# Gated linear recurrence with layer norms and a top-4 mixture of experts

A Trainium2 kernel in raw Bass, and a series of changes to it. Each change is traced through the code, then its result is given.

The kernel first walks 4096 tokens in `NSTEP` = 8 steps of 512: the tensor engine forms decay and input products, the scalar engine applies sigmoid and bias, the vector engine scans and normalises, and gpsimd supplies residuals, reciprocal deviations and the low halves of a two-part fp16 copy of the rows. Gate logits made along the way select four of eight experts per token, and gpsimd scatters the rows into `xs` by expert. Feed-forward blocks of 256 rows run after the walk: ten shared-expert blocks, the routed blocks under run-time trip counts, and six more shared blocks. The sync queue loads `rows`, the tensor engine transposes and multiplies, the scalar and vector engines gate, and expert results go through `eo` to be gathered and summed into `y`. Explicit counting semaphores order everything across engines and DMAs.

## The inputs

The reference program's inputs, by name, type and shape:

~~~text
L0_attn_x: float32 [2, 2048, 256]
L0_attn_Wd: float32 [256, 256]
L0_attn_bd: float32 [256]
L0_attn_Wi: float32 [256, 256]
L0_attn_bi: float32 [256]
L0_attn_gamma: float32 [256]
L0_attn_beta: float32 [256]
L0_ffn_Wg: float32 [8, 256]
L0_ffn_routing_bias: float32 [8]
L0_ffn_W1: float32 [8, 682, 256]
L0_ffn_W2: float32 [8, 682, 256]
L0_ffn_W3: float32 [8, 256, 682]
L0_ffn_Ws1: float32 [682, 256]
L0_ffn_Ws2: float32 [682, 256]
L0_ffn_Ws3: float32 [256, 682]
~~~

## The kernel

This version passes the check below. Parts that the changes do not touch are left out, as marked.

~~~python
from contextlib import ExitStack
import numpy as np
import concourse.bass as bass
from concourse import mybir
P = 128
ALU = mybir.AluOpType
ACT = mybir.ActivationFunctionType
F32 = mybir.dt.float32
F16 = mybir.dt.float16
U32 = mybir.dt.uint32
AX_X = mybir.AxisListType.X
I32 = mybir.dt.int32
LN_EPS = 1e-5
TT = 512
JT = TT // P
TB = 256
JB = TB // P
XS = 16.0
WS = 64.0
def dims(H, D):
    full = H // P
    rem = H - full * P
    return full, rem, D // P
class Tally:
    def __init__(self, eng, sem, per_turn=0, turn=0, base=0):
        self.eng, self.sem, self.base, self.n = eng, sem, base + turn * per_turn, 0
    def add(self, ins):
        self.n += 1
        return ins.then_inc(self.sem, 1)
    def wait(self):
        self.eng.wait_ge(self.sem, self.base + self.n)
def build(nc, xT, x_tok, small, wpack, out):
    E1 = wpack.shape[0]
    E = E1 - 1
    K = 4
    N, D = x_tok.shape
    B = 2
    H = 682
    FC, REM, KD = dims(H, D)
    NC = FC + 1
    NT = N // P
    NSTEP = N // TT
    AHEAD = 3
    NS = N // TB
    S1 = 10
    S2 = NS - S1
    EXTRA = [0, 1, 2, 3, 3, 1]
    NR = K * N // TB + E
    MW = KD * (2 * FC + 1) * P
    DW = NC * D
    HVS = 4
    SLOTS = 3
    GS = 4
    R2 = 64
    BIG = 32768.0
    OG, OB, OR, OC, OGW = 0, D, 2 * D, 2 * D + E, 2 * D + E + 4
    OW = OGW + KD * E
    SM = OW + 2 * KD * D
    assert small.shape[1] == SM and KD == 2 and B == 2 and NR * TB < BIG
    assert len(EXTRA) == S2 and sum(EXTRA) == S1
    xs = nc.dram_tensor("xs", [NR * TB, 2 * D], F16, kind="Internal").ap()
    eo = nc.dram_tensor("eo", [NR * TB, D], F32, kind="Internal").ap()
    ctx = ExitStack()
    with ctx:
        def sb(name, shape, dt):
            return ctx.enter_context(nc.sbuf_tensor(name, shape, dt))
        def sem(name):
            return ctx.enter_context(nc.semaphore(name))
        sm = sb("sm", [P, SM], F32)
        ident = sb("ident", [P, P], F32)
        tri = sb("tri", [P, P], F16)
        ones = sb("ones", [P, P], F16)
        zeros = sb("zeros", [P, D], F32)
        y = sb("y", [P, NT, D], F32)
        y_hl = sb("y_hl", [P, NT, 2, D], F16)
        work = sb("work", [P, 15, KD * TT], F32)
        def kt(n):
            return work[:, n, :].rearrange("p (k t) -> p k t", k=KD)
        def jd(n):
            return work[:, n, :].rearrange("p (j d) -> p j d", j=JT)
        xt, dec, inj, st, u, zr, yb = ([v(2 * n + b) for b in range(B)]
                                       for n, v in enumerate((kt, kt, kt, kt, jd, jd, jd)))
        yT = kt(14)
        hot = work[:, 10, :]
        hot2 = work[:, 11, :]
        SETW = (MW + DW) // (KD * TT) + 1
        assert 2 * SETW <= 10
        ident_h = sb("ident_h", [P, P], F16)
        neg_half = sb("neg_half", [P, JT], F32)
        carry = sb("carry", [P, B, KD], F32)
        stat = sb("stat", [P, 8, 6], F32)
        mv1 = [sb(f"mv1{b}", [P, JT, 2], F32) for b in range(B)]
# ... lines 93 to 104 left out
        mask = sb("mask", [P, NT, E], F32)
        mask_h = sb("mask_h", [P, NT, E], F16)
        seg = sb("seg", [P, E, NT], F32)
        tot = sb("tot", [P, E, NT], F32)
# ... lines 109 to 118 left out
        pad_at = sb("pad_at", [P, E, JB], U32)
        stage = sb("stage", [P, MW + DW], F32)
        wshared = sb("wshared", [P, 2 * (MW + DW)], F16)
        def weight_set(flat):
            return (flat[:, 0:2 * MW].rearrange("p (s n) -> p s n", s=2),
                    flat[:, 2 * MW:2 * (MW + DW)].rearrange("p (s n) -> p s n", s=2))
        wa, w3 = zip(*[weight_set(f) for f in
                       [work[:, w * SETW:(w + 1) * SETW, :].rearrange("p n f -> p (n f)").bitcast(F16)
                        for w in range(2)] + [wshared]])
        SH = 2
        rows = sb("rows", [P, JB, 2 * D], F16)
        xb = sb("xb", [P, 2, KD, TB], F16)
        sil = sb("sil", [P, SLOTS, TB], F32)
        g32 = sb("g32", [P, SLOTS, TB], F32)
        g_hi = sb("g_hi", [P, NC, TB], F16)
        g_lo = sb("g_lo", [P, FC, TB], F16)
        eb = sb("eb", [P, JB, D], F32)
        back = [sb(f"back{q}", [P, D], F32) for q in range(GS)]
# ... lines 137 to 140 left out
        psA = ctx.enter_context(nc.psum_tensor("psA", [P, 4, 512], F32))
        psB = ctx.enter_context(nc.psum_tensor("psB", [P, 2, 512], F32))
        psC = ctx.enter_context(nc.psum_tensor("psC", [P, 2, 512], F32))
        PO = 0
# ... lines 145 to 149 left out
        s_id = sem("s_id")
        s_const = sem("s_const")
        s_pool = sem("s_pool")
        s_pool2 = sem("s_pool2")
# ... lines 154 to 173 left out
        s_gate = sem("s_gate")
        s_gev = sem("s_gev")
        s_e4 = sem("s_e4")
        s_exp = sem("s_exp")
# ... lines 178 to 188 left out
        s_rows = sem("s_rows")
        s_fill = sem("s_fill")
        s_xtr = sem("s_xtr")
        s_x = sem("s_x")
# ... lines 193 to 211 left out
        bi = sm[:, OC + 2:OC + 4]
        wg = sm[:, OGW:OGW + KD * E]
        wdi = sm[:, OW:OW + 2 * KD * D].rearrange("p (w k e) -> p w k e", w=2, k=KD)
        NCONST = 13
        steps = range(NSTEP)
        def tok(s):
            return (s % B) * (N // B) + s // B * TT
        def counted(eng, sem_, value):
            eng.wait_ge(sem_, value)
            eng.sem_inc(s_passed, 1)
        def one(ap, t):
            return ap[:, bass.ds(t, 1), :].rearrange("p a d -> p (a d)")
        def block_range(eng, e):
            n = eng.value_load(blocks[0:1, 0, bass.ds(e, 1)], min_val=1, max_val=NS)
            return n, eng.value_load(blocks[0:1, 1, bass.ds(e, 1)], min_val=0, max_val=NR)
        FINISH = [[S1 + i] + list(range(sum(EXTRA[:i]), sum(EXTRA[:i + 1]))) for i in range(S2)]
        def experts(eng, run):
            with eng.Fori(0, E // 2) as p:
                for u_ in range(2):
                    e = 2 * p + u_
                    run(e, u_, *block_range(eng, e))
        def all_blocks(eng):
            n, before = block_range(eng, E - 1)
            return eng.snap(before + n)
        @block.sync
        def _(sp):
            sp.dma_start(sm[:, :], small).then_inc(s_small, 16)
            FB = NR * TB // P // NSTEP
            fill = eo.rearrange("(i n p) d -> i p n d", i=NSTEP, p=P)
            def load_turned(s):
                if s >= B:
                    sp.wait_ge(s_mm, 4 * (s - B) + 4)
                sp.dma_start(xt[s % B], xT[:, :, tok(s):tok(s) + TT]).then_inc(s_xt[s % B], 16)
            load_turned(0)
            for s in steps:
                if s + 1 < NSTEP:
                    load_turned(s + 1)
                if s >= B:
                    sp.wait_ge(s_r, s - B + 1)
                    sp.wait_ge(s_hl, s - B + 1)
                sp.dma_start(u[s % B], x_tok[tok(s):tok(s) + TT, :].rearrange("(j p) d -> p j d", p=P))\
                    .then_inc(s_xtok[s % B], 16)
                if s == 0:
                    sp.wait_ge(s_const, NCONST)
                if s > 1:
                    sp.wait_ge(s_fill, 16 * (s - 1))
                if s:
                    sp.dma_start(fill[s - 1], zeros[:, :].unsqueeze(1).to_broadcast([P, FB, D])).then_inc(s_fill, 16)
            sp.wait_ge(s_fill, 16 * (NSTEP - 1))
            sp.dma_start(fill[NSTEP - 1], zeros[:, :].unsqueeze(1).to_broadcast([P, FB, D])).then_inc(s_fill, 16)
            def load_shared(b, i):
                if not isinstance(b, int) or b > 0:
                    sp.wait_ge(s_xtr, b)
                sp.dma_start(rows[:, :, :], y_hl[:, bass.ds(JB * i, JB), :, :].rearrange("p j s d -> p j (s d)"))\
                    .then_inc(s_rows, 16)
            sp.wait_ge(s_hl, NSTEP)
            load_shared(0, 0)
            with sp.Fori(1, S1) as i:
                load_shared(i, i)
            sp.wait_ge(s_blocks, 1)
            sp.wait_ge(s_pads, 16 * E * JB)
            for e in range(E):
                if e < K:
                    sp.wait_ge(s_scat[e], 16 * NT)
                n, before = block_range(sp, e)
                with sp.Fori(0, n) as i:
                    b = nc.s_assert_within(sp.snap(before + i), 0, NR - 1)
                    sp.wait_ge(s_xtr, S1 + b)
                    sp.dma_start(rows[:, :, :], xs[bass.ds(b * TB, TB), :].rearrange("(j p) d -> p j d", p=P))\
                        .then_inc(s_rows, 16)
            r = all_blocks(sp)
            with sp.Fori(S1, NS) as i:
                load_shared(r + i, i)
        @block.gpsimd
        def _(pool):
            pool.memset(ident[:, :], 0.0).then_inc(s_id, 1)
            pool.memset(tri[:, :], 1.0).then_inc(s_id, 1)
            pool.memset(ident_h[:, :], 0.0).then_inc(s_id, 1)
            pool.memset(seg[:, :, :], 1.0).then_inc(s_id, 1)
            pool.wait_ge(s_id, 4)
            pool.affine_select(out=ident[:, :], in_=ident[:, :], compare_op=ALU.not_equal, fill=1.0, base=0,
                               pattern=[[-1, P]], channel_multiplier=1).then_inc(s_const, 1)
            pool.affine_select(out=ident_h[:, :], in_=ident_h[:, :], compare_op=ALU.not_equal, fill=1.0, base=0,
                               pattern=[[-1, P]], channel_multiplier=1).then_inc(s_const, 1)
            pool.affine_select(out=tri[:, :], in_=tri[:, :], compare_op=ALU.is_gt, fill=0.0, base=0,
                               pattern=[[1, P]], channel_multiplier=-1).then_inc(s_const, 1)
            pool.memset(seg[:, :, 0:1], 0.0).then_inc(s_const, 1)
            pool.memset(ones[:, :], 1.0).then_inc(s_const, 1)
            pool.memset(one8[:, :], 1.0).then_inc(s_const, 1)
            pool.memset(zeros[:, :], 0.0).then_inc(s_const, 1)
            pool.memset(neg_half[:, :], -0.5).then_inc(s_const, 1)
            pool.memset(carry[:, :, :], 0.0).then_inc(s_const, 1)
            pool.memset(g_hi[:, :, :], 0.0).then_inc(s_const, 1)
            pool.memset(w3[SH][:, 1, FC * D:DW], 0.0).then_inc(s_const, 1)
            pool.iota(iota_e[:, :], pattern=[[1, E]], base=0, channel_multiplier=0,
                      allow_small_or_imprecise_dtypes=True).then_inc(s_const, 1)
            pool.iota(iota_r[:, :], pattern=[[P, JB]], base=0, channel_multiplier=1,
                      allow_small_or_imprecise_dtypes=True).then_inc(s_const, 1)
            pool.sem_inc(s_of, 1)
            pool.sem_inc(s_g32, HVS)
            pool.sem_inc(s_g, SLOTS)
            pool.sem_inc(s_eo, 16)
            pool.wait_ge(s_small, 16)
            pool.wait_ge(s_const, NCONST)
            t = Tally(pool, s_pool)
            def rstd(mv, rs, mv_sem, s, rs_sem):
                pool.wait_ge(mv_sem, s + 1)
                t.add(pool.tensor_scalar(ve[:, :], mv[:, :, 1], 1.0, LN_EPS, ALU.mult, ALU.add))
                t.wait()
                t.add(pool.tensor_tensor(rs[:, :], ve[:, :], neg_half[:, :], ALU.pow))
                t.wait()
                pool.sem_inc(rs_sem, 1)
            def residual(s):
                b = s % B
                pool.wait_ge(s_xtok[b], 16 * (s // B) + 16)
                t.add(pool.tensor_scalar(u[b], u[b], 2.0, 1.0, ALU.mult, ALU.mult))
                t.wait()
                pool.tensor_tensor(u[b], u[b], beta.unsqueeze(1).to_broadcast([P, JT, D]), ALU.add).then_inc(s_u, 1)
            def low_rows(s):
                b = s % B
                g0 = tok(s) // P
                pool.wait_ge(s_hi, s + 1)
                t.add(pool.tensor_scalar(u[b], yb[b], XS, 1.0, ALU.mult, ALU.mult))
                t.wait()
                pool.tensor_tensor(y_hl[:, g0:g0 + JT, 1, :], u[b], y_hl[:, g0:g0 + JT, 0, :], ALU.subtract)\
                    .then_inc(s_hl, 1)
            residual(0)
            for s in steps:
# ... lines 340 to 343 left out
                rstd(mv2[b], rs2[b], s_mv2, s, s_rs2)
                if s + 1 < NSTEP:
                    residual(s + 1)
            low_rows(NSTEP - 1)
            MP = MW // 4
            pieces = [(a * MP, MP) for a in range(4)]
            def fetch(n):
                pool.dma_start(stage[:, :], wpack[n]).then_inc(s_stage, 16)
            def convert(n, w):
                pool.wait_ge(s_stage, 16 * n + 16)
                t = Tally(pool, s_pool2, 12, n)
                for a, m in pieces + [(MW, DW)]:
                    hi = wa[w][:, 0, a:a + m] if a < MW else w3[w][:, 0, :]
                    t.add(pool.tensor_scalar(hi, stage[:, a:a + m], WS, 1.0, ALU.mult, ALU.mult))
                    t.add(pool.tensor_scalar(stage[:, a:a + m], stage[:, a:a + m], WS, 1.0, ALU.mult, ALU.mult))
                t.wait()
                for a, m in pieces:
                    pool.tensor_tensor(wa[w][:, 1, a:a + m], stage[:, a:a + m], wa[w][:, 0, a:a + m], ALU.subtract)
                a, m = MW, FC * D
                t.add(pool.tensor_tensor(w3[w][:, 1, 0:m], stage[:, a:a + m], w3[w][:, 0, 0:m], ALU.subtract))
                t.add(pool.tensor_tensor(w3[w][0:R2, 1, m:DW], stage[0:R2, a + m:a + DW], w3[w][0:R2, 0, m:DW],
                                         ALU.subtract))
                t.wait()
                assert t.n == 12
                pool.sem_inc(s_wset, 1)
            fetch(0)
            convert(0, SH)
            fetch(1)
            pool.wait_ge(s_mm, 4 * NSTEP)
            pool.wait_ge(s_st, 2 * NSTEP)
            pool.wait_ge(s_r, NSTEP)
            pool.wait_ge(s_hl, NSTEP)
            for w in range(2):
                last = pool.memset(w3[w][:, 1, FC * D:DW], 0.0)
            last.then_inc(s_const, 1)
            pool.wait_ge(s_const, NCONST + 1)
            convert(1, 0)
            fetch(2)
            pool.wait_ge(s_place, 1)
            for k in range(K):
                for n in range(NT):
                    pool.indirect_dma_start(
                        out=xs, out_offset=bass.IndirectOffsetOnAxis(ap=place[:, k, n:n + 1], axis=0),
                        in_=y_hl[:, n, :, :].rearrange("p s d -> p (s d)"), in_offset=None).then_inc(s_scat[k], 16)
                if k == 0:
                    pool.wait_ge(s_padat, 1)
                    for e in range(E):
                        for j in range(JB):
                            pool.indirect_dma_start(
                                out=xs, out_offset=bass.IndirectOffsetOnAxis(ap=pad_at[:, e, j:j + 1], axis=0),
                                in_=zeros[:, :].bitcast(F16), in_offset=None, bounds_check=NR * TB - 1, oob_is_err=False)\
                                .then_inc(s_pads, 16)
                if k == 1:
                    convert(2, 1)
                    fetch(3)
            pool.wait_ge(s_blocks, 1)
            def after(e):
                n, before = block_range(pool, e)
                return pool.snap(before + n)
            t3 = Tally(pool, s_pool3)
            turn = [0]
            def gather(k, n):
                q = turn[0] % GS
                if turn[0] >= GS:
                    pool.wait_ge(s_sum, turn[0] - GS + 1)
                pool.indirect_dma_start(
                    out=back[q][:, :], out_offset=None, in_=eo,
                    in_offset=bass.IndirectOffsetOnAxis(ap=place[:, k, n:n + 1], axis=0)).then_inc(s_back[q], 16)
                turn[0] += 1
            def add_rows(k, n, m):
                q = m % GS
                pool.wait_ge(s_back[q], 16 * (m // GS + 1))
                t3.add(pool.tensor_scalar(back[q][:, :], back[q][:, :], wk[:, n, k:k + 1], 1.0, ALU.mult, ALU.mult))
                t3.wait()
                pool.tensor_tensor(y[:, n, :], y[:, n, :], back[q][:, :], ALU.add).then_inc(s_sum, 1)
            def combine(k):
                order = list(range(NT)) if k < K - 1 else [n for pairs in FINISH for q in pairs
                                                           for n in range(q * JB, (q + 1) * JB)]
                for a, n in enumerate(order):
                    gather(k, n)
                    if a >= GS - 1:
                        add_rows(k, order[a - GS + 1], turn[0] - GS)
                for a in range(NT - GS + 1, NT):
                    add_rows(k, order[a], turn[0] - NT + a)
# ... lines 428 to 439 left out
        def _(act):
            act.wait_ge(s_small, 16)
            def acts(s):
                b = s % B
                if s >= B:
                    act.wait_ge(s_scan, 2 * (s - B) + 2)
                for m in range(KD):
                    act.wait_ge(s_mm, 4 * s + 2 * m + 1)
                    act.activation(dec[b][:, m, :], psA[:, 2 * m, :], ACT.Sigmoid, bias=bd[:, m:m + 1])\
                        .then_inc(s_mmfree, 1)
                    act.wait_ge(s_mm, 4 * s + 2 * m + 2)
                    act.activation(inj[b][:, m, :], psA[:, 2 * m + 1, :], ACT.Identity, bias=bi[:, m:m + 1])\
                        .then_inc(s_mmfree, 1)
            def copies(s):
                b = s % B
                g0 = tok(s) // P
                act.wait_ge(s_yb, s + 1)
                act.activation(y_hl[:, g0:g0 + JT, 0, :], yb[b], ACT.Copy, scale=XS).then_inc(s_hi, 1)
                act.wait_ge(s_yt, s + 1)
                act.activation(yT, psC[:, :, :], ACT.Copy).then_inc(s_yT, 1)
                act.activation(y[:, g0:g0 + JT, :], yb[b], ACT.Copy).then_inc(s_ycopy, 1)
            for s in range(AHEAD):
                acts(s)
            for s in steps:
                if s:
                    copies(s - 1)
                if s + AHEAD < NSTEP:
                    acts(s + AHEAD)
            copies(NSTEP - 1)
            act.wait_ge(s_e4, 1)
            act.activation(ex[:, :, :], ex[:, :, :], ACT.Exp).then_inc(s_exp, 1)
            act.activation(sil[:, 0, 0:2], bd, ACT.Silu).then_inc(s_act, 1)
            act.wait_ge(s_act, 1)
            def ffn_block(g, mid=None):
                def silu(c):
                    act.wait_ge(s_hv, NC * g + c + 1)
                    act.wait_ge(s_g32, NC * g + c + 1 - SLOTS + HVS)
                    n = P if c < FC else REM
                    act.activation(sil[0:n, c % SLOTS, :] if c < FC else sil[R2:R2 + n, c % SLOTS, :],
                                   psA[0:n, c % HVS, 0:TB], ACT.Silu, scale=1.0 / (XS * WS)).then_inc(s_sil, 1)
                def high(c):
                    act.wait_ge(s_g32, NC * g + c + 1 + HVS)
                    n = P if c < FC else REM
                    act.activation(g_hi[0:n, c, :], g32[0:n, c % SLOTS, :], ACT.Copy).then_inc(s_ghi, 1)
                for c in range(NC):
                    silu(c)
                    if c:
                        high(c - 1)
                    if c == 2 and mid:
                        mid()
                high(NC - 1)
            def expert_rows(e, w, n, before):
                with act.Fori(0, n) as i:
                    r = nc.s_assert_within(act.snap(before + i), 0, NR - 1)
                    g = r + S1
                    ffn_block(g)
                    act.wait_ge(s_w3, g + 1)
                    act.wait_ge(s_eo, 16 * r + 16)
                    act.activation(eb[:, :, :], psB[:, :, 0:D], ACT.Copy).then_inc(s_of, 1)
                    act.wait_ge(s_of, g + 2)
                    act.dma_start(eo[bass.ds(r * TB, TB), :].rearrange("(j p) d -> p j d", p=P), eb[:, :, :])\
                        .then_inc(s_eo, 16)
            with act.Fori(0, S1) as g:
                ffn_block(g)
            act.wait_ge(s_fill, 16 * NSTEP)
            act.wait_ge(s_blocks, 1)
            experts(act, expert_rows)
            r = all_blocks(act)
            stored = [0]
            def store(i):
                act.wait_ge(s_fin, i + 1)
                first, more = FINISH[i][0], FINISH[i][1:]
                for q, m in [(first, 1)] + ([(more[0], len(more))] if more else []):
                    act.dma_start(out[q * TB:(q + m) * TB, :].rearrange("(j p) d -> p j d", p=P),
                                  y[:, q * JB:(q + m) * JB, :]).then_inc(s_out, 16)
                    stored[0] += 1
            for i in range(S2):
                ffn_block(r + S1 + i, mid=(lambda: store(i - 1)) if i else None)
            store(S2 - 1)
            act.wait_ge(s_out, 16 * stored[0])
        @block.tensor
        def _(pe):
            pe.wait_ge(s_small, 16)
            pe.wait_ge(s_const, NCONST)
            def products(s):
                b = s % B
                pe.wait_ge(s_xt[b], 16 * (s // B) + 16)
                for m in range(KD):
                    for w in range(2):
                        q = 2 * m + w
                        if s:
                            pe.wait_ge(s_mmfree, 4 * (s - 1) + q + 1)
                        for k in range(KD):
                            last = pe.matmul(psA[:, q, :], wdi[:, w, k, m * P:(m + 1) * P], xt[b][:, k, :],
                                             start=(k == 0), stop=(k == KD - 1))
                        last.then_inc(s_mm, 1)
            def states(s):
                b = s % B
                pe.wait_ge(s_scan, 2 * s + 2)
                for h in range(2):
                    if s:
                        pe.wait_ge(s_zfree, 2 * (s - 1) + h + 1)
                    for j in range(2):
                        for m in range(KD):
                            t0 = (2 * h + j) * P
                            last = pe.transpose(psB[:, h, j * D + m * P:j * D + (m + 1) * P],
                                                st[b][:, m, t0:t0 + P], ident[:, :])
                    last.then_inc(s_st, 1)
            def y_turned(s):
                b = s % B
                pe.wait_ge(s_yb, s + 1)
                if s:
                    pe.wait_ge(s_gev, s)
                for k in range(KD):
                    for j in range(JT):
                        last = pe.transpose(psC[:, k, j * P:(j + 1) * P], yb[b][:, j, k * P:(k + 1) * P], ident[:, :])
                last.then_inc(s_yt, 1)
            def gates(s):
                pe.wait_ge(s_yT, s + 1)
                for j in range(JT):
                    for k in range(KD):
                        last = pe.matmul(psC[:, 0, j * E:(j + 1) * E], yT[:, k, j * P:(j + 1) * P],
                                         wg[:, k * E:(k + 1) * E], start=(k == 0), stop=(k == KD - 1))
                last.then_inc(s_gate, 1)
            for s in range(AHEAD):
                products(s)
                if s == 1:
                    states(0)
            for s in steps:
                if s:
                    y_turned(s - 1)
                if s + AHEAD < NSTEP:
                    products(s + AHEAD)
                if s:
                    gates(s - 1)
                if s + 1 < NSTEP:
                    states(s + 1)
            y_turned(NSTEP - 1)
            gates(NSTEP - 1)
            def ranks():
                pe.wait_ge(s_mask, 1)
                m = mask_h[:, :, :].rearrange("p t e -> p (t e)")
                pe.matmul(psC[:, 1, 0:NT * E], tri[:, :], m, start=True, stop=True)
                pe.matmul(psC[:, 1, NT * E:2 * NT * E], ones[:, :], m, start=True, stop=True).then_inc(s_rank, 1)
            def turn_rows(b):
                pe.wait_ge(s_rows, 16 * b + 16)
                turned = psC[:, PO, :].bitcast(F16)
                for q in range(2 * KD):
                    for j in range(JB):
                        last = pe.transpose(turned[:, q * TB + j * P:q * TB + (j + 1) * P],
                                            rows[:, j, q * P:(q + 1) * P], ident_h[:, :])
                last.then_inc(s_xtr, 1)
            def ffn_block(w, g, nxt=True):
                pe.wait_ge(s_x, g + 1)
                W = wa[w][:, :, :].rearrange("p s (k c n) -> p s k c n", k=KD, n=P)
                W3 = w3[w][:, :, :].rearrange("p s (c d) -> p s c d", d=D)
                def side(dst, ci):
                    for k in range(KD):
                        for n, (ws, xs_) in enumerate([(0, 0), (0, 1), (1, 0)]):
                            last = pe.matmul(dst, W[:, ws, k, ci, :], xb[:, xs_, k, :],
                                             start=(k == 0 and n == 0), stop=(k == KD - 1 and n == 2))
                    return last
                for c in range(NC):
                    before = c - 4 if c >= 4 else (c + 4 if c + 4 < NC else c) - NC
                    pe.wait_ge(s_g32, NC * g + before + 1 + HVS)
                    last = side(psA[:, c % HVS, 0:TB], 2 * c)
                    if c < FC:
                        last = side(psA[:, c % HVS, TB:2 * TB], 2 * c + 1)
                    last.then_inc(s_hv, 1)
                    if c == 2 and nxt:
                        turn_rows(g + 1)
                pe.wait_ge(s_of, g + 1)
                for c in range(NC):
                    pe.wait_ge(s_g, NC * g + c + 1 + SLOTS)
                    for j in range(JB):
                        o = psB[:, j, 0:D]
                        if c < FC:
                            for n, (a, ws) in enumerate([(g_hi, 0), (g_hi, 1), (g_lo, 0)]):
                                pe.matmul(o, a[:, c, j * P:(j + 1) * P], W3[:, ws, c, :],
                                          start=(c == 0 and n == 0), stop=False)
                        else:
                            r = R2 + REM
                            for ws in range(2):
                                last = pe.matmul(o, g_hi[0:r, c, j * P:(j + 1) * P], W3[0:r, ws, c, :],
                                                 start=False, stop=(ws == 1))
                last.then_inc(s_w3, 1)
            pe.wait_ge(s_gev, NSTEP)
            turn_rows(0)
            pe.wait_ge(s_wset, 1)
            ffn_block(SH, 0)
            ffn_block(SH, 1)
            ranks()
            with pe.Fori(2, S1) as g:
                ffn_block(SH, g)
            def expert(e, w, n, before):
                counted(pe, s_wset, e + 2)
                with pe.Fori(0, n) as i:
                    ffn_block(w, before + i + S1)
            pe.wait_ge(s_blocks, 1)
            experts(pe, expert)
            r = all_blocks(pe)
            with pe.Fori(S1, NS - 1) as i:
                ffn_block(SH, r + i)
            ffn_block(SH, r + NS - 1, nxt=False)
        @block.vector
        def _(dve):
            dve.wait_ge(s_small, 16)
            dve.wait_ge(s_const, NCONST)
            t = Tally(dve, s_dve)
            def scans(s):
                b = s % B
                dve.wait_ge(s_mmfree, 4 * s + 4)
                if s >= B:
                    dve.wait_ge(s_st, 2 * (s - B) + 2)
                for m in range(KD):
                    dve.tensor_tensor_scan(st[b][:, m, :], dec[b][:, m, :], inj[b][:, m, :], carry[:, b, m:m + 1],
                                           ALU.mult, ALU.add).then_inc(s_scan, 1)
                dve.wait_ge(s_scan, 2 * s + 2)
                t.add(dve.tensor_copy(carry[:, b, :], st[b][:, :, TT - 1]))
# ... lines 659 to 690 left out
            def second_norm(s):
                b = s % B
                dve.wait_ge(s_rs2, s + 1)
                if s >= B:
                    dve.wait_ge(s_ycopy, s - B + 1)
                    dve.wait_ge(s_hl, s - B + 1)
                for j in range(JT):
                    ins = dve.tensor_scalar(yb[b][:, j, :], zr[b][:, j, :], mv2[b][:, j, 0:1], rs2[b][:, j:j + 1],
                                            ALU.subtract, ALU.mult)
                ins.then_inc(s_yb, 1)
            def logits(s):
                g0 = tok(s) // P
                dve.wait_ge(s_gate, s + 1)
                dve.tensor_tensor(gate[:, g0:g0 + JT, :], psC[:, 0, 0:JT * E].rearrange("p (t e) -> p t e", e=E),
                                  rb.unsqueeze(1).to_broadcast([P, JT, E]), ALU.add).then_inc(s_gev, 1)
            for s in range(2):
                scans(s)
            for s in steps:
                first_norm(s)
                if s:
                    logits(s - 1)
                if s + 2 < NSTEP:
                    scans(s + 2)
                second_norm(s)
            logits(NSTEP - 1)
            t = Tally(dve, s_route)
            def te(ap):
                return ap.unsqueeze(1).to_broadcast([P, NT, E])
            cnt_rows = [cnt[:, n, :] for n in range(5)]
            nblk, upto, start, limit, tail = cnt_rows
            flat = "p e t -> p (e t)"
            def largest():
                dve.wait_ge(s_gev, NSTEP)
                for n in range(NT):
                    ins = dve.max(top[:, n, :], gate[:, n, :])
                t.add(ins)
                t.wait()
                dve.tensor_tensor(ex[:, :, :], gate[:, :, :], top[:, :, 0:1].to_broadcast([P, NT, E]), ALU.subtract)\
                    .then_inc(s_e4, 1)
# ... lines 730 to 743 left out
            def count():
# ... lines 745 to 755 left out
                t.wait()
                t.add(dve.tensor_scalar(cnt_i[:, 0, :], inc[:, :, NT - 1], 1.0, TB - 1.0, ALU.mult, ALU.add))
                t.wait()
                t.add(dve.tensor_single_scalar(cnt_i[:, 1, :], cnt_i[:, 0, :], TB.bit_length() - 1,
                                               ALU.logical_shift_right))
                t.wait()
# ... lines 762 to 769 left out
            def places():
                t.add(dve.tensor_tensor(inc[:, :, :], inc[:, :, :], tot[:, :, :], ALU.subtract))
                t.add(dve.scalar_tensor_tensor(tail, start, float(TB), cnt_i[:, 0, :], ALU.mult, ALU.add))
                t.wait()
                t.add(dve.scalar_tensor_tensor(inc[:, :, :], start.unsqueeze(2).to_broadcast([P, E, NT]), float(TB),
                                               inc[:, :, :], ALU.mult, ALU.add))
                t.wait()
# ... lines 777 to 789 left out
            def weights():
                t.add(dve.tensor_scalar(limit, upto, float(TB), None, ALU.mult))
                t.add(dve.tensor_tensor(pad[:, :, :], tail.unsqueeze(2).to_broadcast([P, E, JB]),
                                        iota_r[:, :].unsqueeze(1).to_broadcast([P, E, JB]), ALU.add))
                t.wait()
                t.add(dve.tensor_scalar(pad[:, :, :], pad[:, :, :], 1.0 - TB, None, ALU.add))
                t.wait()
                t.add(dve.tensor_tensor(pad2[:, :, :], pad[:, :, :], limit.unsqueeze(2).to_broadcast([P, E, JB]),
# ... lines 798 to 811 left out
            def split_x(b):
                dve.wait_ge(s_xtr, b + 1)
                dve.tensor_copy(xb[:, :, :, :].rearrange("p s k t -> p (s k t)"), psC[:, PO, :].bitcast(F16))\
                    .then_inc(s_x, 1)
            def ffn_block(g, nxt=True):
                def gated(c):
                    dve.wait_ge(s_g, NC * g + c + 1)
                    dve.wait_ge(s_sil, NC * g + c + 1)
                    r0, n = (0, P) if c < FC else (R2, REM)
                    src = psA[:, c % HVS, TB:2 * TB] if c < FC else psA[R2:R2 + REM, c % HVS, 0:TB]
                    dve.scalar_tensor_tensor(g32[0:n, c % SLOTS, :], src, 1.0 / (XS * WS),
                                             sil[r0:r0 + n, c % SLOTS, :], ALU.mult, ALU.mult).then_inc(s_g32, 1)
                def low(c):
                    dve.wait_ge(s_ghi, NC * g + c + 1)
                    if c < FC:
                        dst, n = g_lo[:, c, :], P
                    else:
                        dst, n = g_hi[R2:R2 + REM, c, :], REM
                    dve.tensor_tensor(dst, g32[0:n, c % SLOTS, :], g_hi[0:n, c, :], ALU.subtract).then_inc(s_g, 1)
                for c in range(NC):
                    gated(c)
                    if c:
                        low(c - 1)
                low(NC - 1)
                if nxt:
                    split_x(g + 1)
            def add_shared(g, i):
                dve.wait_ge(s_w3, g + 1)
                for j in range(JB):
                    n = i * JB + j
                    ins = dve.scalar_tensor_tensor(one(y, n), psB[:, j, 0:D], 1.0 / WS, one(y, n), ALU.mult, ALU.add)
                ins.then_inc(s_of, 1)
# ... lines 844 to 851 left out
            def expert_rows(e, w, n, before):
                with dve.Fori(0, n) as i:
                    ffn_block(before + i + S1)
# ... lines 855 to 896 left out
def pack(a):
    x = np.asarray(a["L0_attn_x"])
    B, T, D = x.shape
    x_tok = np.ascontiguousarray(x.reshape(B * T, D))
    xT = np.ascontiguousarray(x_tok.T.reshape(D // P, P, B * T).transpose(1, 0, 2))
    def cols(v):
        return np.asarray(v).reshape(D // P, P).T
    def rows(m):
        m = np.asarray(m)
        return m.reshape(D // P, P, -1).transpose(1, 0, 2).reshape(P, -1)
# ... lines 907 to 915 left out
    FC, REM, KD = dims(H, D)
    up = np.zeros((E1, P, KD, 2 * FC + 1, P), W1.dtype)
    for n, w in enumerate((W1, W2)):
        wt = w.transpose(0, 2, 1).reshape(E1, KD, P, H).transpose(0, 2, 1, 3)
        up[:, :, :, n:2 * FC:2, :] = wt[..., :FC * P].reshape(E1, P, KD, FC, P)
        up[:, :, :, 2 * FC, n * 64:n * 64 + REM] = wt[..., FC * P:]
    down = np.zeros((E1, P, FC + 1, D), W3.dtype)
    w3t = W3.transpose(0, 2, 1)
    down[:, :, :FC] = w3t[:, :FC * P].reshape(E1, FC, P, D).transpose(0, 2, 1, 3)
    for n in range(2):
        down[:, n * 64:n * 64 + REM, FC] = w3t[:, FC * P:]
    wpack = np.concatenate([up.reshape(E1, P, -1), down.reshape(E1, P, -1)], axis=2)
    return {"xT": xT, "x_tok": x_tok, "small": np.ascontiguousarray(small), "wpack": np.ascontiguousarray(wpack)}
def kernel(**inputs):
    import concourse.bacc as bacc
    from concourse.bass_utils import run_bass_kernel_spmd
    arrays = pack(inputs)
    nc = bacc.Bacc("TRN2", target_bir_lowering=False, num_devices=1)
    args = [nc.dram_tensor(n, v.shape, mybir.dt.from_np(v.dtype), kind="ExternalInput").ap()
            for n, v in arrays.items()]
    out = nc.dram_tensor("out", arrays["x_tok"].shape, F32, kind="ExternalOutput").ap()
    build(nc, *args, out)
    r = run_bass_kernel_spmd(nc, [arrays], core_ids=[0])
    return r.results[0]["out"].reshape(inputs["L0_attn_x"].shape)
~~~

## The check

Each version is built for the chip and then run in the instruction-level simulator with its race detector on. The run must end, and the outputs must be finite and agree with the reference within bounds. A version can fail by a data race (a PSUM bank conflict among them), a semaphore race, a deadlock, NaN or inf, wrong values, a read of memory that it has not written, or a refusal by the build. The simulator fills memory that was never written with NaN and refuses most reads of bytes that still belong to an earlier tile.

## Change 1, to the kernel above

~~~diff
--- before.py
+++ after.py
@@ -623,7 +623,6 @@
                                 last = pe.matmul(o, g_hi[0:r, c, j * P:(j + 1) * P], W3[0:r, ws, c, :],
                                                  start=False, stop=(ws == 1))
                 last.then_inc(s_w3, 1)
-            pe.wait_ge(s_gev, NSTEP)
             turn_rows(0)
             pe.wait_ge(s_wset, 1)
             ffn_block(SH, 0)
~~~

The change removes the tensor engine's wait for `s_gev` to reach `NSTEP` ahead of `turn_rows(0)`. Two things are to be checked: whether the remaining wait on `s_rows` in `turn_rows(0)` places its writes to `psC[:, PO, :]` after the read of `psC[:, 0, ...]` in `logits(NSTEP - 1)`, and whether every other access to that bank by `gates` and `copies` has finished by then.

`load_shared(0, 0)` raises `s_rows` to 16, and the sync queue issues it after `sp.wait_ge(s_hl, NSTEP)`. With S1 + S2 = 16 blocks of 256 tokens, `NSTEP` is 8. The eighth `s_hl` comes from `low_rows(7)`, which waits for `s_hi` at 8; `copies(7)` raises that after `s_yb` reaches 8, which `second_norm(7)` signals. On the vector queue `logits(NSTEP - 1)` stands behind `second_norm(7)`, so this chain never passes through its read. Its own signal is `s_gev`, and the last wait on `s_gev` ahead of `turn_rows(0)` is the one in `y_turned(7)`, for 7.

`gates` runs on the tensor engine, whose matmuls complete in program order. `gates(7)` waited for `s_yT` at 8, so the read in `copies(7)` is over, and the 7 covers `logits(6)`.

That leaves `logits(7)`. `gates(7)` raises `s_gate` to 8 and the vector engine reads `psC[:, 0, ...]`; with `s_rows` at 16 the tensor engine writes transposes into the same bank on all 128 partitions. The Trainium skill's PSUM page says that hardware does not arbitrate such an overlap.

Verdict: it fails with a data race.

Result: the version failed with a data race.

~~~text
PsumBankConflict: PSUM bank conflict (core 0): PE WRITE(psC) and the earlier DVE READ(psC) both use PSUM bank 6, partitions 0-31, and nothing orders them: the earlier instruction is DVE instruction #256 and engine PE is only synchronized with DVE instructions through #255. Two engines may not access one 2048-byte PSUM bank within the same 32-partition quadrant at the same time, reads included and whether or not their bytes overlap (here partitions 0-127 on DVE and 0-127 on PE): the bank is one single-ported RAM per partition and the hardware does not arbitrate. On trn2 the NEFF runs to completion and NRT reports TRAINIUM_NC_ERROR_TYPE_PSUM_COLLISION (NRT_EXEC_COMPLETED_WITH_ERR, code 1004), a colliding read can return corrupted data and a colliding Activation or DVE write is mostly dropped; measured for every pairing of a PE write, an Activation read or write and a DVE read or write in one block, clean across quadrants and across banks. Order the two with a semaphore wait, or put them on different banks. (neuron-cc's scheduler fences such pairs, in a pass concourse does not run; Tile serializes the accesses to each PSUM bank.)
[cut]
~~~

## Change 2, to the kernel above

~~~diff
--- before.py
+++ after.py
@@ -521,10 +521,10 @@
         def _(pe):
             pe.wait_ge(s_small, 16)
             pe.wait_ge(s_const, NCONST)
-            def products(s):
+            def products(s, ms=range(KD)):
                 b = s % B
                 pe.wait_ge(s_xt[b], 16 * (s // B) + 16)
-                for m in range(KD):
+                for m in ms:
                     for w in range(2):
                         q = 2 * m + w
                         if s:
@@ -569,9 +569,11 @@
                 if s:
                     y_turned(s - 1)
                 if s + AHEAD < NSTEP:
-                    products(s + AHEAD)
+                    products(s + AHEAD, [0])
                 if s:
                     gates(s - 1)
+                if s + AHEAD < NSTEP:
+                    products(s + AHEAD, [1])
                 if s + 1 < NSTEP:
                     states(s + 1)
             y_turned(NSTEP - 1)
~~~

The change splits `products(s + AHEAD)` in the tensor engine's main loop into its two `m` halves and issues `gates(s - 1)` between them. Two things are to be checked: whether the `s_yT` wait in `gates(s - 1)` can be met without the second half having been issued, and whether `s_mm` still counts the products in the order that `acts` and `load_turned` assume.

`gates(s - 1)` waits for `s_yT` at s, raised by `copies(s - 1)`. That needs `s_yb` at s, for which `y_turned(s - 1)` has already waited on the tensor queue, and `s_yt` at s, which `y_turned(s - 1)` raises. Ahead of `copies(s - 1)` the scalar queue holds `acts(s + 2)`, whose largest `s_mm` wait is 4 * (s + 2) + 4 = 4s + 12. Products 0 to s + 2 supply exactly 4s + 12, all issued in earlier iterations. Its `s_scan` wait of 2s + 2 is met by `scans(s)`, which the vector queue runs before `second_norm(s - 1)`. Nothing here needs the second half of `products(s + 3)`.

`gates` increments only `s_gate`. The first half adds two to `s_mm` for m = 0, the second two for m = 1, the order in which `acts` waits for 4s + 2m + 1 and 4s + 2m + 2. `load_turned` waits for all four counts of a step before it overwrites `xt[b]`, so the second half still reads its own data. Each accumulation group in `psA` stays whole, and `gates` writes `psC`.

Verdict: it passes the check.

Result: the version passed the check.

## Change 3, to the kernel above

~~~diff
--- before.py
+++ after.py
@@ -380,6 +380,7 @@
             convert(1, 0)
             fetch(2)
             pool.wait_ge(s_place, 1)
+            pool.wait_ge(s_fill, 16)
             for k in range(K):
                 for n in range(NT):
                     pool.indirect_dma_start(
~~~

The change makes the gpsimd queue wait for `s_fill` to reach 16 before it issues the scatters into `xs`. Two things are to be checked: whether the sync queue's first fill can complete without anything that gpsimd does after this wait, and whether `s_fill` at 16 identifies one completed fill, with no second fill in flight contributing to that count.

`fill[0]` is issued by the sync queue at s = 1. Ahead of it stand `sp.wait_ge(s_const, NCONST)` at s = 0 and, in `load_turned(2)`, a wait for `s_mm` at 4. The 13 counts of `s_const` come from gpsimd's start-up: three selects, eight memsets and two iotas, all far ahead of the new wait. The four counts of `s_mm` come from `products(0)`, which needs `s_small`, `s_const` and `s_xt[0]`, and for s = 0 skips the `s_mmfree` wait. None of these depends on a scatter or on anything behind the new line, so `s_fill` reaches 16 and gpsimd proceeds.

At s = 2 the sync queue executes `sp.wait_ge(s_fill, 16 * (s - 1))`, a wait for 16, before it issues `fill[1]`. Each later step waits for all earlier fills in the same way, and the last fill follows a wait for 112. One fill at most is in flight, so the first 16 increments all belong to `fill[0]`. The fill writes `eo` and the scatters write `xs`, so the scatters do not need this order.

Verdict: it passes the check.

Result: the version passed the check.
